# A change to a kernel

A Trainium2 kernel in Tile for eight cores. Each change is traced through the code before it is run; then its result is given, and at the end why.

## The inputs

From the reference program:

~~~python
kernel_name = 'mk_xattn_ffn_d1_seqx_r4_45e52d'
~~~

The reference program's inputs, by name, type and shape, before any split over the cores:

~~~text
x: bfloat16 [16, 112, 1024]
ctx_4096: bfloat16 [16, 375, 1024]
L0_xattn_wq: bfloat16 [1024, 1024]
L0_xattn_wk: bfloat16 [256, 1024]
L0_xattn_wv: bfloat16 [256, 1024]
L0_xattn_wo: bfloat16 [1024, 1024]
L0_xattn_ln_w: bfloat16 [1024]
L0_ffn_weight: bfloat16 [1024, 1024]
L0_ffn_bias: bfloat16 [1024]
L0_ffn_gate_w: bfloat16 [8, 1024]
L0_ffn_in_channel_scale: bfloat16 [8, 1024]
L0_ffn_out_channel_scale: bfloat16 [8, 1024]
~~~

## The kernel

This version passes the check below.

~~~python
import concourse.bass as bass
import concourse.tile as tile
from concourse import mybir
from concourse.masks import make_identity
BF = mybir.dt.bfloat16
F32 = mybir.dt.float32
ACT = mybir.ActivationFunctionType
ALU = mybir.AluOpType
AX = mybir.AxisListType
R8 = ("core_a", "core_b", "hbm")
def input_shard_spec():
    return {
        "x": (R8, None, None),
        "ctx_4096": (R8, None, None),
    }
def kernel(tc, ins, outs):
    nc = tc.nc
    out = outs[0]
    NB, Q, S, D = 2, 112, 375, 1024
    KT, ST = 8, 3
    SK = 125
    SCALE = 1.0 / (32.0 ** 0.5)
    x_d, c_d = ins["x"], ins["ctx_4096"]
    from contextlib import ExitStack
    with ExitStack() as es:
        sb = es.enter_context(tc.sbuf_pool(name="sb", bufs=1))
        wk = es.enter_context(tc.sbuf_pool(name="wk", bufs=2))
        rb_p = es.enter_context(tc.sbuf_pool(name="rb", bufs=1))
        pa = es.enter_context(tc.psum_pool(name="pa", bufs=2))
        ps = es.enter_context(tc.psum_pool(name="ps", bufs=3))
        es.enter_context(tc.manual_schedule(engines={mybir.EngineType.PE, mybir.EngineType.Activation, mybir.EngineType.DVE}))
        cflat = c_d.rearrange("b s d -> (b s) d")
        SP = 384
        COFF = [0, NB * S - SP]
        CSH = [0, S - (NB * S - SP)]
        cT = [sb.tile([128, KT, SP], BF, name=f"cT{b}") for b in range(NB)]
        wkT = sb.tile([128, KT, 256], BF, name="wkT")
        wvT = sb.tile([128, KT, 256], BF, name="wvT")
        wqN_t = rb_p.tile([128, 2, KT, 512], BF, tag="A", name="wqN")
        wqT_t = rb_p.tile([128, 2, KT, 512], BF, tag="B", name="wqT")
        woT = [sb.tile([128, KT, 512], BF, name=f"woT{h}") for h in range(2)]
        wfT = [sb.tile([128, KT, 512], BF, name=f"wfT{h}") for h in range(2)]
        x_sb = sb.tile([Q, NB, D], BF, name="x_sb")
        lnr = sb.tile([KT, 128], BF, name="lnr")
        gw = sb.tile([8, D], BF, name="gw")
        ics = sb.tile([8, D], BF, name="ics")
        ocs = sb.tile([8, D], BF, name="ocs")
        bias = sb.tile([Q, D], BF, name="bias")
        def ldT(eng, dst, src):
            eng.dma_start_transpose(out=dst, in_=src)
        wq_d, wk_d = ins["L0_xattn_wq"], ins["L0_xattn_wk"]
        ldT(nc.sync, wkT[:, 0:4, :], wk_d[:, 0:512])
        ldT(nc.sync, cT[0][:, 0:4, :], cflat[COFF[0]:COFF[0] + SP, 0:512])
        ldT(nc.sync, wkT[:, 4:8, :], wk_d[:, 512:1024])
        nc.sync.dma_start(out=x_sb[:], in_=x_d.rearrange("b q d -> q b d"))
        ldT(nc.sync, cT[0][:, 4:8, :], cflat[COFF[0]:COFF[0] + SP, 512:1024])
        ldT(nc.sync, wvT[:], ins["L0_xattn_wv"][:, :])
        for h in range(2):
            for c in range(2):
                ldT(nc.sync, wqN_t[:, h, c * 4:c * 4 + 4, :], wq_d[h * 512:h * 512 + 512, c * 512:c * 512 + 512])
        ldT(nc.sync, cT[1][:], cflat[COFF[1]:COFF[1] + SP, :])
        for h in range(2):
            ldT(nc.sync, wfT[h][:], ins["L0_ffn_weight"][h * 512:(h + 1) * 512, :])
        for h in range(2):
            ldT(nc.sync, woT[h][:], ins["L0_xattn_wo"][h * 512:(h + 1) * 512, :])
        junk = sb.tile([128, 512], BF, name="junk")
        nc.vector.memset(junk[:], 0.0)
        ones = sb.tile([128, 32], BF, name="ones")
        nc.vector.memset(ones[:], 1.0)
        ident = sb.tile([128, 128], BF, name="ident")
        make_identity(nc, ident[:])
        nc.gpsimd.dma_start(out=lnr[:], in_=ins["L0_xattn_ln_w"].rearrange("(k p) -> k p", p=128))
        for late in (gw, ics, ocs, bias):
            nc.gpsimd.tensor_copy(late[0:1, 0:1], wqN_t[0:1, 1, 3, 0:1])
        nc.gpsimd.dma_start(out=gw[:], in_=ins["L0_ffn_gate_w"][:, :])
        nc.gpsimd.dma_start(out=ics[:], in_=ins["L0_ffn_in_channel_scale"][:, :])
        nc.gpsimd.dma_start(out=ocs[:], in_=ins["L0_ffn_out_channel_scale"][:, :])
        nc.gpsimd.dma_start(out=bias[:], in_=ins["L0_ffn_bias"][:].unsqueeze(0).to_broadcast([Q, D]))
        nc.scalar.preload_act_table_set("natural_log_exp_and_others")
        def warm(n, cols=512):
            pw = ps.tile([128, 512], F32, tag="sc", name="pw")
            for _ in range(n):
                nc.tensor.matmul(pw[:, :cols], lhsT=junk[:, 0:128], rhs=junk[:, :cols], start=True, stop=True)
        kT = sb.tile([128, 2, NB, S], BF, name="kT")
        v_sb = sb.tile([SK, NB * ST, 256], BF, name="v_sb")
        xnT = sb.tile([128, KT, NB, Q], BF, name="xnT")
        qT = sb.tile([128, 2, NB, 4, Q], BF, name="qT")
        attnT = sb.tile([128, NB, 8, Q], BF, name="attnT")
        gwT = sb.tile([128, KT, 8], BF, name="gwT")
        lnwf = sb.tile([128, KT], F32, name="lnwf")
        mine = [sb.tile([Q, D], BF, name=f"mine{b}") for b in range(NB)]
        def kmm(pk, b, gh, ks):
            for k in ks:
                nc.tensor.matmul(pk[:], lhsT=wkT[:, k, gh * 128:(gh + 1) * 128], rhs=cT[b][:, k, CSH[b]:CSH[b] + S],
                                 start=(k == 0), stop=(k == KT - 1))
        def kproj(b, gh):
            pk = pa.tile([128, S], F32, tag="pa")
            kmm(pk, b, gh, range(KT))
            nc.vector.tensor_copy(kT[:, gh, b, :], pk[:])
        def vproj(b, t, eng=None):
            c0 = CSH[b] + t * SK
            pv_ = pa.tile([SK, 256], F32, tag="pa")
            for k in range(KT):
                nc.tensor.matmul(pv_[:], lhsT=cT[b][:, k, c0:c0 + SK], rhs=wvT[:, k, :],
                                 start=(k == 0), stop=(k == KT - 1))
            if eng == "a":
                nc.scalar.copy(v_sb[:, b * ST + t, :], pv_[:])
            else:
                nc.vector.tensor_copy(v_sb[:, b * ST + t, :], pv_[:])
        def mean_rstd(srcs, mul, eps):
            st = wk.tile([Q, 2, 6], F32, tag="st")
            for h in range(2):
                nc.vector.bn_stats(st[:, h, :], srcs[h])
            mv = wk.tile([Q, 2], F32, tag="mv")
            nc.vector.bn_aggr(mv[:], st[:].rearrange("p a b -> p (a b)"))
            rs = wk.tile([Q, 1], F32, tag="rs")
            nc.vector.tensor_scalar(rs[:], mv[:, 1:2], mul, eps, ALU.mult, ALU.add)
            nc.scalar.activation(rs[:], rs[:], ACT.Ln)
            nc.scalar.activation(rs[:], rs[:], ACT.Exp, scale=-0.5)
            return mv, rs
        def xstats():
            mv = wk.tile([Q, NB, 2], F32, tag="mvx")
            for b in range(NB):
                st_ = wk.tile([Q, 2, 6], F32, tag="st")
                for h in range(2):
                    nc.vector.bn_stats(st_[:, h, :], x_sb[:, b, h * 512:(h + 1) * 512])
                nc.vector.bn_aggr(mv[:, b, :], st_[:].rearrange("p a b -> p (a b)"))
            rs = wk.tile([Q, NB], F32, tag="rsx")
            nc.vector.tensor_scalar(rs[:], mv[:, :, 1], 1.0 + 1e-5, 1e-10, ALU.mult, ALU.add)
            nc.scalar.activation(rs[:], rs[:], ACT.Ln)
            nc.scalar.activation(rs[:], rs[:], ACT.Exp, scale=-0.5)
            return mv, rs
        def xnorm(b, mv, rs):
            xn = wk.tile([Q, D], BF, tag="xn")
            nc.vector.tensor_scalar(xn[:], x_sb[:, b, :], mv[:, b, 0:1], rs[:, b:b + 1], ALU.subtract, ALU.mult)
            return xn
        def xtr(b, xn):
            pt = pa.tile([128, KT, 128], BF, tag="pa")
            for k in range(KT):
                nc.tensor.transpose(pt[:, k, :Q], xn[:, k * 128:(k + 1) * 128], ident[:Q, :Q])
            if b == 1:
                nc.scalar.copy(xnT[:, :, b, :], pt[:, :, :Q])
            else:
                nc.vector.tensor_copy(xnT[:, :, b, :], pt[:, :, :Q])
        def permute(gh, k, eng):
            o = wqT_t[:, gh, k, :].rearrange("p (r g d) -> p g r d", r=4, g=4)
            i = wqN_t[:, gh, k, :].rearrange("p (g r d) -> p g r d", r=4, g=4)
            if eng == "a":
                nc.scalar.activation(o, i, ACT.Copy, scale=lnwf[:, k:k + 1])
            else:
                nc.vector.tensor_scalar(o, i, lnwf[:, k:k + 1], None, ALU.mult)
        def qmm(dst, gh, r, ks):
            for k in ks:
                nc.tensor.matmul(dst, lhsT=wqT_t[:, gh, k, r * 128:r * 128 + 128], rhs=xnT[:, k],
                                 start=(k == 0), stop=(k == KT - 1))
        def qproj1(gh, r):
            pq = pa.tile([128, NB, Q], F32, tag="pa")
            qmm(pq[:], gh, r, range(KT))
            nc.vector.tensor_copy(qT[:, gh, :, r, :], pq[:])
        eTs = {}
        def score(b, gh, t):
            if (b, gh) not in eTs:
                eTs[b, gh] = wk.tile([SK, ST, 4, 4, Q], BF, tag="eT", name=f"eT{b}{gh}")
            eT = eTs[b, gh]
            scs = [ps.tile([SK, 2, 512], F32, tag="sc", name="sc") for _ in range(2)]
            for g in range(4):
                pr = slice(g * 32, g * 32 + 32)
                nc.tensor.matmul(scs[g // 2][:, g % 2, :4 * Q], lhsT=kT[pr, gh, b, t * SK:(t + 1) * SK],
                                 rhs=qT[pr, gh, b].rearrange("p r q -> p (r q)"), start=True, stop=True)
            for g2 in range(2):
                nc.scalar.activation(eT[:, t, g2 * 2:g2 * 2 + 2].rearrange("p g r q -> p g (r q)"),
                                     scs[g2][:, :, :4 * Q], ACT.Exp, scale=SCALE)
        def pv(b, gh, g2, late=False):
            eT = eTs[b, gh]
            if late:
                po = ps.tile([128, 2, 2 * Q], F32, tag="sc", name="po")
            else:
                po = pa.tile([128, 2, 2 * Q], F32, tag="pa", name="po")
            for t in range(ST):
                for r in range(4):
                    pr = slice(r * 32, r * 32 + 32)
                    nc.tensor.matmul(po[pr, 1, :], lhsT=ones[:SK, :], rhs=eT[:, t, 2 * g2:2 * g2 + 2, r, :],
                                     start=(t == 0), stop=(t == ST - 1), tile_position=(0, r * 32))
            for g in (2 * g2, 2 * g2 + 1):
                for t in range(ST):
                    for r in range(4):
                        pr = slice(r * 32, r * 32 + 32)
                        vc = (gh * 4 + g) * 32
                        nc.tensor.matmul(po[pr, 0, (g % 2) * Q:(g % 2 + 1) * Q], lhsT=v_sb[:, b * ST + t, vc:vc + 32], rhs=eT[:, t, g, r, :],
                                         start=(t == 0), stop=(t == ST - 1), tile_position=(0, r * 32))
            pos[b, gh, g2] = po
        pos = {}
        def pvn(b, gh, g2s):
            W = {}
            for g2 in g2s:
                po = pos[b, gh, g2]
                dT = wk.tile([128, 7, 32], F32, tag="dT", name="dT")
                nc.vector.transpose(dT[:].rearrange("p a b -> p (a b)"), po[:, 1, :])
                W[g2] = (po, dT)
            for g2 in g2s:
                po, dT = W[g2]
                rc = wk.tile([128, 7], F32, tag="rc", name="rc")
                nc.vector.reciprocal(rc[:], dT[:, :, 0])
                W[g2] = (po, dT, rc)
            for g2 in g2s:
                po, dT, rc = W[g2]
                nc.vector.tensor_copy(dT[:], rc[:].unsqueeze(2).to_broadcast([128, 7, 32]))
            for g2 in g2s:
                po, dT, rc = W[g2]
                rr = wk.tile([128, 2 * Q], F32, tag="rr", name="rr")
                nc.vector.transpose(rr[:], dT[:].rearrange("p a b -> p (a b)"))
                W[g2] = (po, rr)
            for g2 in g2s:
                po, rr = W[g2]
                g0 = gh * 4 + g2 * 2
                nc.vector.tensor_tensor(attnT[:, b, g0:g0 + 2, :].rearrange("p g q -> p (g q)"), po[:, 0, :], rr[:], ALU.mult)
        def pvn_act(b, gh, g2):
            po = pos[b, gh, g2]
            rr = wk.tile([128, 2 * Q], F32, tag="rr", name="rr")
            nc.scalar.activation(rr[:], po[:, 1, :], ACT.Ln)
            nc.scalar.activation(rr[:], rr[:], ACT.Exp, scale=-1.0)
            g0 = gh * 4 + g2 * 2
            nc.vector.tensor_tensor(attnT[:, b, g0:g0 + 2, :].rearrange("p g q -> p (g q)"), po[:, 0, :], rr[:], ALU.mult)
        def sign_act(h, k, n):
            nc.scalar.activation(wfT[h][:, k:k + n, :], wfT[h][:, k:k + n, :], ACT.Sign)
        def sign_cmp(eng, h, k, n):
            w = wfT[h][:, k:k + n, :]
            ng = wk.tile([128, n, 512], BF, tag="ng" + eng, name="ng")
            e = nc.vector if eng == "v" else nc.gpsimd
            e.tensor_scalar(ng[:], w, 0.0, None, ALU.is_lt)
            e.tensor_scalar(w, w, 0.0, None, ALU.is_gt)
            e.tensor_tensor(w, w, ng[:], ALU.subtract)
        def gates():
            pt = pa.tile([128, KT, 8], BF, tag="pa", name="pt")
            for k in range(KT):
                nc.tensor.transpose(pt[:, k, :], gw[:, k * 128:(k + 1) * 128], ident[:8, :8])
            nc.vector.tensor_copy(gwT[:], pt[:])
        def omm(pp, b, h, ts):
            for t in ts:
                nc.tensor.matmul(pp, lhsT=attnT[:, b, t, :], rhs=woT[h][:, t, :],
                                 start=(t == 0), stop=(t == KT - 1))
        def oadd(pp, x1, b, h):
            hs = slice(h * 512, h * 512 + 512)
            nc.vector.tensor_tensor(x1[:, hs], pp, x_sb[:, b, hs], ALU.add)
        def new_x1(b):
            return wk.tile([Q, D], F32, tag="x1", name=f"x1_{b}")
        def new_pp():
            return pa.tile([Q, 512], F32, tag="pa", name="pp")[:]
        st = [dict() for _ in range(NB)]
        def ln_st(b, x1, h):
            d = st[b]
            if h == 0:
                d["st"] = wk.tile([Q, 2, 6], F32, tag="st", name="st")
            nc.vector.bn_stats(d["st"][:, h, :], x1[:, h * 512:(h + 1) * 512])
        def ln_rs(b):
            d = st[b]
            d["mv"] = wk.tile([Q, 2], F32, tag="mv", name="mv")
            nc.vector.bn_aggr(d["mv"][:], d["st"][:].rearrange("p a b -> p (a b)"))
            d["rs"] = wk.tile([Q, 1], F32, tag="rs", name="rs")
            nc.vector.tensor_scalar(d["rs"][:], d["mv"][:, 1:2], 1.0, 1e-5, ALU.mult, ALU.add)
        def ln_act(b):
            d = st[b]
            nc.scalar.activation(d["rs"][:], d["rs"][:], ACT.Ln)
            nc.scalar.activation(d["rs"][:], d["rs"][:], ACT.Exp, scale=-0.5)
        def ln_xf(b, x1):
            d = st[b]
            d["xf"] = wk.tile([Q, D], BF, tag="xf", name="xf")
            nc.vector.tensor_scalar(d["xf"][:], x1[:], d["mv"][:, 0:1], d["rs"][:], ALU.subtract, ALU.mult)
            d["x1b"] = wk.tile([Q, D], F32, tag="x1b", name="x1b")
            nc.gpsimd.tensor_tensor(d["x1b"][:], x1[:], bias[:], ALU.add)
        def ffn_tr(b):
            d = st[b]
            pt = ps.tile([128, KT, 128], BF, tag="sc", name="pt")
            for k in range(KT):
                nc.tensor.transpose(pt[:, k, :Q], d["xf"][:, k * 128:(k + 1) * 128], ident[:Q, :Q])
            d["xfT"] = wk.tile([128, KT, Q], BF, tag="xfT", name="xfT")
            nc.vector.tensor_copy(d["xfT"][:], pt[:, :, :Q])
        def ffn_gate(b):
            d = st[b]
            pl = ps.tile([Q, 8], F32, tag="sc", name="pl")
            for k in range(KT):
                nc.tensor.matmul(pl[:], lhsT=d["xfT"][:, k, :], rhs=gwT[:, k, :], start=(k == 0), stop=(k == KT - 1))
            nm = wk.tile([Q, 1], F32, tag="nm", name="nm")
            nc.vector.tensor_reduce(nm[:], pl[:], AX.X, ALU.max, negate=True)
            rt = wk.tile([Q, 8], F32, tag="rt", name="rt")
            sm = wk.tile([Q, 1], F32, tag="sm", name="sm")
            nc.scalar.activation(rt[:], pl[:], ACT.Exp, bias=nm[:], accum_out=sm[:])
            nc.vector.reciprocal(sm[:], sm[:])
            d["rb"] = wk.tile([Q, 8], BF, tag="rb", name="rb")
            nc.vector.tensor_scalar(d["rb"][:], rt[:], sm[:], None, ALU.mult)
        def ffn_rt(b):
            d = st[b]
            pt = ps.tile([8, Q], BF, tag="sc", name="ptr")
            nc.tensor.transpose(pt[:], d["rb"][:], ident[:Q, :Q])
            d["rT"] = wk.tile([8, Q], BF, tag="rT", name="rT")
            nc.vector.tensor_copy(d["rT"][:], pt[:])
        def ffn_scale(b):
            d = st[b]
            d["gT"] = wk.tile([128, KT, Q], BF, tag="gT", name="gT")
            pi = ps.tile([128, 2, 512], F32, tag="sc", name="pi")
            for h in range(2):
                for k in range(4):
                    kk = h * 4 + k
                    nc.tensor.matmul(pi[:, h, k * Q:(k + 1) * Q], lhsT=ics[:, kk * 128:(kk + 1) * 128], rhs=d["rT"][:], start=True, stop=True)
                nc.vector.tensor_tensor(d["gT"][:, h * 4:h * 4 + 4, :].rearrange("p k q -> p (k q)"), pi[:, h, :4 * Q],
                                        d["xfT"][:, h * 4:h * 4 + 4, :].rearrange("p k q -> p (k q)"), ALU.mult)
            pz = ps.tile([Q, 2, 512], F32, tag="sc", name="pz")
            for h in range(2):
                nc.tensor.matmul(pz[:, h, :], lhsT=d["rT"][:], rhs=ocs[:, h * 512:(h + 1) * 512], start=True, stop=True)
            d["osc"] = wk.tile([Q, 2, 512], F32, tag="osc", name="osc")
            nc.scalar.copy(d["osc"][:], pz[:])
        def ffn_mm(b, h, ks=range(KT)):
            d = st[b]
            hs = slice(h * 512, h * 512 + 512)
            if ks[0] == 0:
                d["py"] = pa.tile([Q, 512], F32, tag="pa", name="py")
            py = d["py"]
            for k in ks:
                nc.tensor.matmul(py[:], lhsT=d["gT"][:, k, :], rhs=wfT[h][:, k, :], start=(k == 0), stop=(k == KT - 1))
            if ks[-1] != KT - 1:
                return
            ym = wk.tile([Q, 512], F32, tag="ym", name="ym")
            nc.vector.tensor_tensor(ym[:], py[:], d["osc"][:, h, :], ALU.mult)
            nc.vector.tensor_tensor(mine[b][:, hs], ym[:], d["x1b"][:, hs], ALU.add)
        every = [None, None]
        ov = out.rearrange("(r b) q d -> b q r d", b=NB)
        def gather(b):
            every[b] = rb_p.tile([Q, 8, D], BF, tag="AB"[b], name=f"every{b}")
            with tc.collective(replica_groups=[list(range(8))], shared_outs=[every[b][:]], sems=1) as cc:
                (recv,) = cc.sems
                inc = cc.remote_dma_broadcast_einops(every[b][:], mine[b][:], remote_sem=recv, repeat="R p f -> S p R f")
                cc.wait_inc(recv, inc, acquire=[every[b][:]])
            nc.sync.dma_start(out=ov[b], in_=every[b][:])
        warm(8)
        pks = [pa.tile([128, S], F32, tag="pa", name=f"pk{gh}") for gh in range(2)]
        for gh in range(2):
            kmm(pks[gh], 0, gh, range(0, 4))
        warm(10)
        mvx, rsx = xstats()
        for gh in range(2):
            kmm(pks[gh], 0, gh, range(4, 8))
            nc.vector.tensor_copy(kT[:, gh, 0, :], pks[gh][:])
        xn0 = xnorm(0, mvx, rsx)
        xn1 = xnorm(1, mvx, rsx)
        pt = pa.tile([128, KT], BF, tag="pa", name="ptl")
        nc.tensor.transpose(pt[:], lnr[:], ident[:KT, :KT])
        nc.vector.tensor_copy(lnwf[:], pt[:])
        warm(2)
        vproj(0, 0, "a")
        for k in range(2):
            permute(0, k, "v")
        xtr(0, xn0)
        xtr(1, xn1)
        vproj(0, 1, "a")
        for k in range(2, 4):
            permute(0, k, "v")
        pqs = [ps.tile([128, 2, 512], F32, tag="sc", name=f"pq{i}") for i in range(2)]
        for k in range(4):
            for r in range(4):
                qmm(pqs[r // 2][:, r % 2, :NB * Q], 0, r, [k])
        for k in range(4, KT):
            permute(0, k, "vavv"[k - 4])
        for r in range(4):
            for k in range(4, KT):
                qmm(pqs[r // 2][:, r % 2, :NB * Q], 0, r, [k])
        for i in range(2):
            o = qT[:, 0, :, 2 * i:2 * i + 2, :].rearrange("p b r q -> p r b q")
            i_ = pqs[i][:, :, :NB * Q].rearrange("p r (b q) -> p r b q", b=NB)
            if i == 0:
                nc.vector.tensor_copy(o, i_)
            else:
                nc.scalar.copy(o, i_)
        x1s = [None, None]
        def o0(h):
            def f():
                if h == 0:
                    x1s[0] = new_x1(0)
                pp = new_pp()
                omm(pp, 0, h, range(KT))
                oadd(pp, x1s[0], 0, h)
                ln_st(0, x1s[0], h)
                if h == 1:
                    ln_rs(0)
            return f
        L = lambda f, *a: (lambda: f(*a))
        def perm1():
            for k in range(KT):
                permute(1, k, "v")
        def sg(eng, *ix):
            def f():
                for i in ix:
                    if eng == "a":
                        sign_act(i // 4, (i % 4) * 2, 2)
                    else:
                        sign_cmp(eng, i // 4, (i % 4) * 2, 2)
            return f
        def P(b, gh, g2):
            def f():
                pv(b, gh, g2)
                if b == 0:
                    pvn(b, gh, [g2])
            return f
        def lnx():
            ln_act(0)
            ln_xf(0, x1s[0])
        fills = {
            0: [perm1, L(vproj, 0, 2)], 1: [L(qproj1, 1, 0), L(qproj1, 1, 1)], 2: [L(qproj1, 1, 2), L(qproj1, 1, 3)],
            3: [gates, L(kproj, 1, 0), sg("v", 0, 1), sg("a", 2)], 4: [L(kproj, 1, 1), P(0, 0, 0), sg("a", 3)], 5: [P(0, 0, 1)],
            6: [L(vproj, 1, 0), P(0, 1, 0), sg("a", 4), sg("g", 6, 7)], 7: [L(vproj, 1, 1), P(0, 1, 1)], 8: [o0(0), sg("a", 5)],
            9: [o0(1)], 10: [L(vproj, 1, 2), lnx, P(1, 0, 0)], 11: [P(1, 0, 1)],
        }
        for n in range(12):
            score(n // 6, (n // 3) % 2, n % 3)
            for f in fills.get(n, []):
                f()
        pvn_act(1, 0, 0)
        pvn_act(1, 0, 1)
        ffn_tr(0)
        warm(3)
        pv(1, 1, 0, True)
        pv(1, 1, 1, True)
        pvn_act(1, 1, 0)
        pvn_act(1, 1, 1)
        ffn_gate(0)
        x1 = new_x1(1)
        pp2 = [new_pp(), new_pp()]
        for h in range(2):
            omm(pp2[h], 1, h, range(0, 4))
        ffn_rt(0)
        warm(1)
        ffn_scale(0)
        for h in range(2):
            omm(pp2[h], 1, h, range(4, 8))
            oadd(pp2[h], x1, 1, h)
            ln_st(1, x1, h)
        ln_rs(1)
        ln_act(1)
        ln_xf(1, x1)
        ffn_mm(0, 0)
        ffn_mm(0, 1, range(0, 4))
        ffn_tr(1)
        ffn_mm(0, 1, range(4, 8))
        gather(0)
        ffn_gate(1)
        warm(3)
        ffn_rt(1)
        warm(3)
        ffn_scale(1)
        ffn_mm(1, 0)
        ffn_mm(1, 1)
        gather(1)
~~~

## The check

Each version is built for the chip and then run in the instruction-level simulator with its race detector on. The run must end, and the outputs must be finite and agree with the reference within bounds. A version can fail by a data race, a semaphore race, a deadlock, NaN or inf, wrong values, a read of memory that it has not written, or a refusal by the build. The simulator fills memory that was never written with NaN and refuses most reads of bytes that still belong to an earlier tile. Tile gives a tile its slot at its first write; tiles of one tag take their slots in the order in which the code first writes them, while other ready work may be reordered; a deadlock over slots is found when the kernel is built. The race detector takes semaphore waits and drains, with what follows from them, as order. Queue order serves between TensorE's matmuls and transposes, except in the row-tile case below; on another engine it does not order a compute instruction's write after an earlier compute instruction's read, whatever the distance. It also counts as data races, when nothing orders them, two engines on one PSUM bank and 32-partition quadrant, reads included; two matmuls from different row tiles of one tiling mode into one bank and quadrant; and two Pool instructions in which different Q7 cores both read or both write the same 16 partitions, the cores being counted from each operand's start partition. A wait on an engine's compute instruction covers its earlier compute instructions. Most reads of SBUF or PSUM bytes last written under another tensor's name are refused, padding included.

## Change 1, to the kernel above

~~~diff
--- before.py
+++ after.py
@@ -190,35 +190,92 @@
                                          start=(t == 0), stop=(t == ST - 1), tile_position=(0, r * 32))
             pos[b, gh, g2] = po
         pos = {}
-        def pvn(b, gh, g2s):
-            W = {}
-            for g2 in g2s:
-                po = pos[b, gh, g2]
-                dT = wk.tile([128, 7, 32], F32, tag="dT", name="dT")
-                nc.vector.transpose(dT[:].rearrange("p a b -> p (a b)"), po[:, 1, :])
-                W[g2] = (po, dT)
-            for g2 in g2s:
-                po, dT = W[g2]
-                rc = wk.tile([128, 7], F32, tag="rc", name="rc")
-                nc.vector.reciprocal(rc[:], dT[:, :, 0])
-                W[g2] = (po, dT, rc)
-            for g2 in g2s:
-                po, dT, rc = W[g2]
-                nc.vector.tensor_copy(dT[:], rc[:].unsqueeze(2).to_broadcast([128, 7, 32]))
-            for g2 in g2s:
-                po, dT, rc = W[g2]
-                rr = wk.tile([128, 2 * Q], F32, tag="rr", name="rr")
-                nc.vector.transpose(rr[:], dT[:].rearrange("p a b -> p (a b)"))
-                W[g2] = (po, rr)
-            for g2 in g2s:
-                po, rr = W[g2]
-                g0 = gh * 4 + g2 * 2
-                nc.vector.tensor_tensor(attnT[:, b, g0:g0 + 2, :].rearrange("p g q -> p (g q)"), po[:, 0, :], rr[:], ALU.mult)
+        chk = sb.tile([128, 8], F32, name="chk")
+        fin_cnt = sb.tile([128, 2 * Q], BF, name="fin_cnt")
+        nc.gpsimd.memset(fin_cnt[:], 0.0)
+        flag = sb.tile([1, 1], mybir.dt.int32, name="flag")
+        def guard_flag():
+            good = wk.tile([128, 8], BF, tag="good", name="good")
+            nc.vector.tensor_scalar(good[:], chk[:], 1e15, None, ALU.is_lt)
+            pc = ps.tile([1, 8 + 2 * Q], F32, tag="sc", name="pc")
+            nc.tensor.matmul(pc[:, 0:8], lhsT=ones[:, 0:1], rhs=good[:], start=True, stop=True)
+            nc.tensor.matmul(pc[:, 8:], lhsT=ones[:, 0:1], rhs=fin_cnt[:], start=True, stop=True)
+            cnt = wk.tile([1, 1], F32, tag="cnt", name="cnt")
+            nc.vector.tensor_reduce(cnt[:], pc[:], AX.X, ALU.add)
+            nc.vector.tensor_scalar(flag[:], cnt[:], 8 * 128 * (1 + 2 * Q) - 0.5, None, ALU.is_lt)
+        def exact_attention():
+            an = wk.tile([Q, 2, 4, 4, 32], BF, tag="xn", name="an")
+            kv = v_sb[:].rearrange("p (b t) (h c) -> p b t h c", b=NB, h=2)
+            with tc.For_i(0, NB, 1) as b:
+                bs = bass.ds(b, 1)
+                with tc.For_i(0, 2, 1) as gh:
+                    hs = bass.ds(gh, 1)
+                    ks = wk.tile([128, S], BF, tag="osc", name="ks")
+                    nc.vector.tensor_copy(ks[:], kT[:, hs, bs, :].rearrange("p a b s -> p (a b s)"))
+                    with tc.For_i(0, 4, 1) as r:
+                        rs = bass.ds(r, 1)
+                        qs = wk.tile([128, Q], BF, tag="ind", name="qs")
+                        nc.vector.tensor_copy(qs[:], qT[:, hs, bs, rs, :].rearrange("p a b c q -> p (a b c q)"))
+                        for g in range(4):
+                            pr = slice(g * 32, g * 32 + 32)
+                            sc = ps.tile([Q, 512], F32, tag="sc", name="sc")
+                            nc.tensor.matmul(sc[:, :S], lhsT=qs[pr, :], rhs=ks[pr, :], start=True, stop=True)
+                            nm = wk.tile([Q, 1], F32, tag="nm", name="nm")
+                            nc.vector.tensor_reduce(nm[:], sc[:, :S], AX.X, ALU.max)
+                            nc.vector.tensor_scalar(nm[:], nm[:], -SCALE, None, ALU.mult)
+                            p = wk.tile([Q, 512], BF, tag="ym", name="p")
+                            sm = wk.tile([Q, 1], F32, tag="sm", name="sm")
+                            nc.scalar.activation(p[:, :S], sc[:, :S], ACT.Exp, bias=nm[:], scale=SCALE, accum_out=sm[:])
+                            nc.vector.reciprocal(sm[:], sm[:])
+                            nc.vector.tensor_scalar(p[:, :S], p[:, :S], sm[:], None, ALU.mult)
+                            pt = ps.tile([SK, ST, 128], BF, tag="sc", name="pt")
+                            for t in range(ST):
+                                nc.tensor.transpose(pt[:, t, :Q], p[:, t * SK:(t + 1) * SK], ident[:Q, :Q])
+                            pT = wk.tile([SK, ST, Q], BF, tag="xfT", name="pT")
+                            nc.vector.tensor_copy(pT[:], pt[:, :, :Q])
+                            po = ps.tile([Q, 32], F32, tag="sc", name="po")
+                            for t in range(ST):
+                                nc.tensor.matmul(po[:], lhsT=pT[:, t, :], rhs=kv[:, bs, t, hs, g * 32:g * 32 + 32].rearrange("p a b c -> p (a b c)"),
+                                                 start=(t == 0), stop=(t == ST - 1))
+                            nc.vector.tensor_copy(an[:, hs, g, rs, :].rearrange("p a b c -> p (a b c)"), po[:])
+                pt = ps.tile([128, KT, 128], BF, tag="sc", name="pt")
+                af = an[:].rearrange("p a g r d -> p (a g r d)")
+                for k in range(KT):
+                    nc.tensor.transpose(pt[:, k, :Q], af[:, k * 128:(k + 1) * 128], ident[:Q, :Q])
+                nc.vector.tensor_copy(attnT[:, bs, :, :].rearrange("p a k q -> p (a k) q"), pt[:, :, :Q])
+        def exact_redo():
+            exact_attention()
+            x1c = wk.tile([Q, D], F32, tag="x1", name="x1c")
+            keep = [dict(d) for d in st]
+            for b in range(NB):
+                for h in range(2):
+                    pp = new_pp()
+                    omm(pp, b, h, range(KT))
+                    oadd(pp, x1c, b, h)
+                    ln_st(b, x1c, h)
+                ln_rs(b)
+                ln_act(b)
+                ln_xf(b, x1c)
+                ffn_tr(b)
+                if b == 0:
+                    ffn_gate(b)
+                    ffn_rt(b)
+                    ffn_scale(b)
+                    fin = [ffn_mm(b, h) for h in range(2)]
+                else:
+                    nc.vector.tensor_copy(keep[b]["xfT"][:], st[b]["xfT"][:])
+                    nc.gpsimd.tensor_copy(keep[b]["x1b"][:], st[b]["x1b"][:])
+            for b in range(NB):
+                st[b].update(keep[b])
         def pvn_act(b, gh, g2):
             po = pos[b, gh, g2]
             rr = wk.tile([128, 2 * Q], F32, tag="rr", name="rr")
             nc.scalar.activation(rr[:], po[:, 1, :], ACT.Ln)
-            nc.scalar.activation(rr[:], rr[:], ACT.Exp, scale=-1.0)
+            n = (b * 2 + gh) * 2 + g2
+            nc.scalar.activation(rr[:], rr[:], ACT.Exp, scale=-1.0, accum_out=chk[:, n:n + 1])
+            ind = wk.tile([128, 2 * Q], BF, tag="ind", name="ind")
+            nc.gpsimd.tensor_scalar(ind[:], rr[:], 1e-15, None, ALU.is_gt)
+            nc.gpsimd.tensor_tensor(fin_cnt[:], fin_cnt[:], ind[:], ALU.add)
             g0 = gh * 4 + g2 * 2
             nc.vector.tensor_tensor(attnT[:, b, g0:g0 + 2, :].rearrange("p g q -> p (g q)"), po[:, 0, :], rr[:], ALU.mult)
         def sign_act(h, k, n):
@@ -397,8 +454,7 @@
         def P(b, gh, g2):
             def f():
                 pv(b, gh, g2)
-                if b == 0:
-                    pvn(b, gh, [g2])
+                pvn_act(b, gh, g2)
             return f
         def lnx():
             ln_act(0)
@@ -407,7 +463,7 @@
             0: [perm1, L(vproj, 0, 2)], 1: [L(qproj1, 1, 0), L(qproj1, 1, 1)], 2: [L(qproj1, 1, 2), L(qproj1, 1, 3)],
             3: [gates, L(kproj, 1, 0), sg("v", 0, 1), sg("a", 2)], 4: [L(kproj, 1, 1), P(0, 0, 0), sg("a", 3)], 5: [P(0, 0, 1)],
             6: [L(vproj, 1, 0), P(0, 1, 0), sg("a", 4), sg("g", 6, 7)], 7: [L(vproj, 1, 1), P(0, 1, 1)], 8: [o0(0), sg("a", 5)],
-            9: [o0(1)], 10: [L(vproj, 1, 2), lnx, P(1, 0, 0)], 11: [P(1, 0, 1)],
+            9: [o0(1)], 10: [L(vproj, 1, 2), lnx, L(pv, 1, 0, 0)], 11: [L(pv, 1, 0, 1)],
         }
         for n in range(12):
             score(n // 6, (n // 3) % 2, n % 3)
@@ -429,6 +485,7 @@
         ffn_rt(0)
         warm(1)
         ffn_scale(0)
+        guard_flag()
         for h in range(2):
             omm(pp2[h], 1, h, range(4, 8))
             oadd(pp2[h], x1, 1, h)
@@ -436,10 +493,13 @@
         ln_rs(1)
         ln_act(1)
         ln_xf(1, x1)
+        fv = nc.values_load(flag[0:1, 0:1], min_val=0, max_val=1)
         ffn_mm(0, 0)
         ffn_mm(0, 1, range(0, 4))
         ffn_tr(1)
         ffn_mm(0, 1, range(4, 8))
+        with tc.If(fv > 0):
+            exact_redo()
         gather(0)
         ffn_gate(1)
         warm(3)
~~~

### Trace

1. Hunks in order.
 - Hunk 1 removes `pvn` (tags dT and rc). It adds `chk` [128,8] F32, `fin_cnt` [128,224] BF and `flag` int32, and defines `guard_flag`, `exact_attention` and `exact_redo`. `pvn_act` gains `accum_out=chk[:, n:n + 1]` and two Pool instructions over tag ind.
 - Hunk 2: `P` now always calls `pvn_act`.
 - Hunk 3: fills 10 and 11 use `L(pv, 1, 0, ·)`.
 - Hunk 4: `guard_flag()` follows `ffn_scale(0)`.
 - Hunk 5: `values_load`, then `tc.If(fv > 0): exact_redo()` before `gather(0)`.

2. Coverage of `chk`. The index is `n = (b * 2 + gh) * 2 + g2`. The four `P(0,…)` give 0 to 3. `pvn_act(1,0,0)` and `(1,0,1)` give 4 and 5; `(1,1,0)` and `(1,1,1)` give 6 and 7. Is b=1, gh=0 normalised twice now that `P` has no condition? Fills 10 and 11 call `pv` directly, so each runs once. All eight columns precede `guard_flag`, and `accum_out` into an unset tile is also the form of `sm` in `ffn_gate`.

3. Memory of `fin_cnt`. `nc.gpsimd.memset(fin_cnt[:], 0.0)` writes all 224 columns. Each `pvn_act` adds 0 or 1, reaching at most 8, exact in BF. Both Pool operands are SBUF: `rr` and `ind`. All start at partition 0, so each Q7 core keeps its own 16 partitions. The Trainium skill warns that consecutive Pool instructions are no barrier between Q7 cores; here no core touches another's partitions, and the add chain is a tracked dependency for which Tile sets the semaphores.

4. The removed `pvn`. The waits that go with it are DVE on PE for `po`, and the DVE chain through dT, rc and rr. The replacement is ACT Ln reading `po[:, 1, :]`, ACT Exp on `rr`, then DVE `tensor_tensor` reading `po[:, 0, :]` and `rr`. `po` is 2×224×4 = 1792 bytes, one bank. Can ACT and DVE read it together? The DVE read needs `rr` from Exp, which follows Ln, so the read is behind Ln's completion through tracked dependencies. PE's numerator matmuls in that bank against the Ln are held by the same-bank tracking of a tensor.

5. Slots of pa (2) in the loop. At n=4, kproj's `pk` and `po(0,0,0)`; at n=5 `po(0,0,1)`; at n=6 `vproj(1,0)` needs the slot of `po(0,0,0)`. That is freed by the DVE multiply, which needs ACT Exp, queued behind the exps of score(0,1,1), whose PE work is already issued. At n=7 and n=8 the pattern repeats: `o0(0)` needs `attnT` groups from both gh, and `P(0,1,1)` was traced before it. Every wait points backward in program order, and PE, ACT and DVE follow that order.

6. Tag rr (2 slots) gains a Pool reader. Could Pool be waiting on later PE work? Its other work from the first `pvn_act` to the last is `sg("g", 6, 7)`, which needs the wfT load, and `x1b`, which needs x1 and bias. Neither waits for a later rr, so slots return.

7. `guard_flag` arithmetic. `good` gives 1 per element; `pc[:, 0:8]` sums to 8×128 = 1024. `pc[:, 8:]` sums to 8×128×224 = 229376 when all is fine. The total is 230400, below 2^24 and exact. The threshold is 8·128·(1+224) − 0.5 = 230399.5, so `is_lt` gives 0. The width is 8+224 = 232 columns, 928 bytes, one bank, fully written before the reduce.

8. Two `start=True` matmuls into the same bank: does the second harm the first? The Trainium skill says that first_mm clears bits and not data, and the first is already a finished group. The columns are disjoint, so values stand.

9. ps slots (3, two banks each; pa adds two, 8 in all). Around `guard_flag` the tiles are pi, pz, pc; `ptr` before them was drained by a DVE copy. pc waits on Pool through `fin_cnt`, and Pool waits on nothing later. There is room.

10. Values. Softmax for b=0 is now exp(−ln(sum)), the same route as b=1 in the passing code; both functions lie in the preloaded set. If a denominator leaves [1e-15, 1e15] the branch recomputes. For ordinary scores of a normalised input the flag stays 0; were it 1, the redo must be right.

11. Redo layout. `an` is [Q, gh, g, r, d]; flat index (gh·4+g)·128 + r·32 + d, and block k transposes to attnT slot k with partition r·32+d, matching `g0` in `pvn_act` and `pr` in `pv`. `kv` at `hs, g * 32` equals `vc = (gh * 4 + g) * 32`. Bias −SCALE·max with scale SCALE is the stable exponent. Patterns: `qT[:, hs, bs, rs, :]` has five dims, `an[:, hs, g, rs, :]` four, both as their rearranges name. After all gh, r, g trips every element of `an` is written.

12. Redo tiles against live ones. xfT: `xfT(1)` stays live, since it is read after the If. pT and the new xfT must then share the one other slot, freed from `xfT(0)`. The scheduler takes slots from a free pool, and each pT ends before the next g starts, so one slot suffices. x1b is alike: `x1b(1)` is live, the other rotates. osc, ym and nm carry nothing live. sc in the loop needs sc, pt, po: three slots, each tile drained.

13. After the branch, `keep[b]["xfT"]` and `["x1b"]` are updated in place, and `st[b].update(keep[b])` restores the old handles, so `ffn_gate(1)` and `ffn_scale(1)` read tiles written on either path. `mine[0]` is written by `ffn_mm` on both paths, before `gather(0)`.

14. `row` tiles in the redo: `qs[pr, :]` and `ks[pr, :]` start at the same partition, and each g has its own `sc`, drained before its slot returns. Legal, with K=32.

15. Space. Removed: dT 2×896 and rc. Added: `fin_cnt` 448, ind 2×448, and four small tags. The net is no growth. Are p, pT, ks, an smaller than their tags' tiles? 1024 against 2048, 672 against 1792, 750 against 4096, and 2048 against 2048.

16. Control flow. `an` is allocated outside the loops and first written three loops deep. How the builder treats a first write inside `For_i`, and loops inside `If` under manual ordering, is not printed. The engines all load the same flag, so they branch alike.

17. Weighing. No fault follows from the printed lines. The riskiest new access is the shared-bank read of `po` for b=0, closed by `rr` feeding the DVE multiply. The remaining doubt is a build refusal over nested loops in the branch. The forecast is a pass.

Verdict before the run: it passes the check (chance of passing: 69 in 100).

### Result

The version deadlocked.

~~~text
concourse.bass_interp.DeadlockException: Deadlock detected!
Tile pT_1147 (needed by I-1093, BassTileLoopBlock from kernel.py::209) is waiting for a slot of tag 'xfT' of pool 'wk' (bufs=2); only 1 of that tag's slots is held (by xfT_1082), but this control-flow block can't start until as many are free as its body uses.
If the tiles on a line above must be live at the same time, raise bufs= for their tag or give some of them another tag.
Core 0 deadlocked waiting for tile slot pT_1147 (space=SB, bytes=229376, tag=Some("xfT_wk_98")) in instruction I-1093
Core 0, ins I-1229, InstMatmult from kernel.py::297 deadlocked waiting for instruction I-1226, InstTensorCopy from kernel.py::245 to complete in instruction I-1229
Core 0, ins I-1229, InstMatmult from kernel.py::297 deadlocked waiting for instruction I-1093, BassTileLoopBlock from kernel.py::209 to start in instruction I-1229
Core 0, ins I-1230, InstMatmult from kernel.py::297 deadlocked waiting for instruction I-1226, InstTensorCopy from kernel.py::245 to complete in instruction I-1230
Core 0, ins I-1230, InstMatmult from kernel.py::297 deadlocked waiting for instruction I-1229, InstMatmult from kernel.py::297 to start in instruction I-1230
Core 0, ins I-1231, InstMatmult from kernel.py::297 deadlocked waiting for instruction I-1230, InstMatmult from kernel.py::297 to start in instruction I-1231
Core 0, ins I-1233, Inst
~~~

## Trying a fix

The message says that the loop block I-1093 cannot start: its tile `pT_1147` has tag `xfT` of pool `wk`, bufs=2, and one slot is held by `xfT_1082`. The holder is likely the tile of `ffn_tr(1)`: it is written before the branch and still read by `ffn_gate(1)` and `ffn_scale(1)` after it. Four `pT` tiles per trip rotate over both slots, and the block wants them free before it starts, so one rotating slot is not enough. The added `pT` line with `tag="xfT"` sets this off. The matmul I-1229 only waits behind the loop; the listing is cut after I-1231. One repair is to supply two free slots. Tag `gT` does: `gT` of core batch 0 ends with `ffn_mm(0, 1, range(4, 8))`, and that of batch 1 begins after the branch. The loop's other tags hold nothing live there.

~~~diff
--- before.py
+++ after.py
@@ -232,5 +232,5 @@
                             for t in range(ST):
                                 nc.tensor.transpose(pt[:, t, :Q], p[:, t * SK:(t + 1) * SK], ident[:Q, :Q])
-                            pT = wk.tile([SK, ST, Q], BF, tag="xfT", name="pT")
+                            pT = wk.tile([SK, ST, Q], BF, tag="gT", name="pT")
                             nc.vector.tensor_copy(pT[:], pt[:, :, :Q])
                             po = ps.tile([Q, 32], F32, tag="sc", name="po")
~~~

With `pT` under `gT`, 672 bytes in slots of 1792, both slots are free when the loop block starts, and no space is added. The redo's own `gT` comes after the loop. The risk left is the branch itself: its `xfT` and `x1b` tiles must each rotate through one slot beside a live one. Outside a loop that should suffice, unless the If block also reserves its whole count. A pass is somewhat more likely than not. Chance of passing: 62 in 100.

The patched version passed the check.

The run confirms that the `xfT` demand of `pT` stalled the build and that both `gT` slots were free. It also shows that the branch's own `xfT` and `x1b` tiles can rotate beside a live one. It does not show that the redo computes right values if the flag stays 0, and the patched version was not run on a chip. The patch cures the fault for the check and gives up no part of the change. The check called for no other edit.

## Why change 1 failed

The message states the deciding rule: a loop block starts only when as many slots of a tag are free as its whole body uses. The kernel before the change had no Tile loop or branch; its Python loops are unrolled. Its two `xfT` tiles, one from each `ffn_tr`, fitted `bufs=2`, and straight-line code takes its slots one by one. A release that lies behind the loop cannot help the loop start.

On a chip. The build stops while the instructions are being ordered, so no program exists and nothing reaches a chip.

The trace in hindsight. Step 12 failed. It found that "`xfT(1)` stays live" and then closed with "each pT ends before the next g starts, so one slot suffices". That assumed the loop takes slots tile by tile as straight-line code does. The printed code showed `bufs=2`, four `pT` tiles in one trip and one tile held across the loop.

Step 12's "x1b is alike" holds: two `ln_xf` calls stand inside the branch but outside its loops, beside a live `x1b(1)`, and the patched version builds with them unchanged. The same run bears out one rotating slot for the redo's own `xfT` tiles.

Step 16 left the builder's treatment of loops open, but asked about the first write of `an` and loops inside `If`, not about slots. Step 17's "No fault follows from the printed lines" and its forecast rested on step 12 and fell with it. Its remaining doubt was a build refusal over nested loops; the patched version keeps those loops and the build accepts them.

To carry over. When a change puts a pool tile inside a Tile loop, count the tag's slots the whole body uses (here four `pT` tiles rotate over two) plus those held by other tiles, which the body does not use, live across the loop; the sum must fit `bufs`, even if one slot would do for the tiles in turn.
